# First layer norm's statistics and reciprocal deviations split into three groups (unit 0, unit 1, the rest), with GpSimd's start-up work reordered to match

A Trainium2 kernel in raw Bass, reviewed for correctness before it was run.

## The reference

~~~python
import numpy as np
import jax
import jax.numpy as jnp
def _softmax(x, axis=-1):
    return jax.nn.softmax(x, axis=axis)
def _gelu(x):
    return jax.nn.gelu(x, approximate=True)
def _silu(x):
    return jax.nn.silu(x)
def _sigmoid(x):
    return jax.nn.sigmoid(x)
def _layernorm(x, axis=-1, eps=1e-05):
    m = jnp.mean(x, axis=axis, keepdims=True)
    v = jnp.var(x, axis=axis, keepdims=True)
    return (x - m) / jnp.sqrt(v + eps)
def _scatter_add(tgt, idx, src, axis=0):
    return tgt.at[idx].add(src)
def _segment_sum(src, seg, n):
    return jax.ops.segment_sum(src, seg, n)
kernel_name = 'mk_adaln_d1_jaxref_r8_2c10f5'
def setup_inputs(seed: int=0):
    np.random.seed(seed)
    _w = jnp.asarray
    def _L0_attn_setup():
        import jax, jax.numpy as jnp
        import numpy as np
        import math
        FEATURE_DIM = 16
        NUM_HEADS = 16
        HIDDEN = 128
        HEAD_DIM = HIDDEN // NUM_HEADS
        EPS = 1e-12
        IU, JU = np.triu_indices(FEATURE_DIM, 1)
        RD = math.sqrt(FEATURE_DIM)
        RRD = math.sqrt(RD)
        R2 = math.sqrt(2.0)
        def taylor_feature_map(x):
            x2 = x[..., :, None] * x[..., None, :]
            off = x2[..., IU, JU]
            diag = jnp.square(x)
            ones = jnp.ones_like(x[..., :1])
            return jnp.concatenate([ones, x / RRD, diag / (RD * R2), off / RD], axis=-1)
        key = jax.random.key(seed)
        k0, k1, k2, k3, k4 = jax.random.split(key, 5)
        b, t = (2, 64)
        s = 1.0 / math.sqrt(HIDDEN)
        return {'hidden_states': jax.random.normal(k0, (b, t, HIDDEN), jnp.float32), 'Wq': jax.random.normal(k1, (NUM_HEADS * FEATURE_DIM, HIDDEN), jnp.float32) * s, 'Wk': jax.random.normal(k2, (NUM_HEADS * FEATURE_DIM, HIDDEN), jnp.float32) * s, 'Wv': jax.random.normal(k3, (HIDDEN, HIDDEN), jnp.float32) * s, 'Wo': jax.random.normal(k4, (HIDDEN, HIDDEN), jnp.float32) * s}
    _L0_attn_in = _L0_attn_setup()
    def _L0_ffn_setup():
        import jax, jax.numpy as jnp
        import numpy as np
        CAPACITY_FACTOR = 1.0
        key = jax.random.key(seed)
        ks = jax.random.split(key, 5)
        B, S, D, E, F = (2, 256, 128, 8, 512)
        x = jax.random.normal(ks[0], (B, S, D), dtype=jnp.float32)
        Ws = jax.random.normal(ks[1], (D, E), dtype=jnp.float32) * (1.0 / np.sqrt(D))
        bs = jnp.zeros((E,), dtype=jnp.float32)
        W1 = jax.random.normal(ks[2], (E, D, F), dtype=jnp.float32) * (1.0 / np.sqrt(D))
        b1 = jnp.zeros((E, F), dtype=jnp.float32)
        W2 = jax.random.normal(ks[3], (E, F, D), dtype=jnp.float32) * (1.0 / np.sqrt(F))
        b2 = jnp.zeros((E, D), dtype=jnp.float32)
        return {'x': x, 'Ws': Ws, 'bs': bs, 'W1': W1, 'b1': b1, 'W2': W2, 'b2': b2}
    _L0_ffn_in = _L0_ffn_setup()
    _L0_c = _w((lambda *s: np.random.randn(*s).astype(np.float32) * 0.05)(16, 128))
    _L0_wmod = _w((lambda *s: np.random.randn(*s).astype(np.float32) * 0.05)(128, 6 * 128) * 128 ** (-0.5))
    _d = {'L0_attn_hidden_states': _L0_attn_in['hidden_states'], 'L0_attn_Wq': _L0_attn_in['Wq'], 'L0_attn_Wk': _L0_attn_in['Wk'], 'L0_attn_Wv': _L0_attn_in['Wv'], 'L0_attn_Wo': _L0_attn_in['Wo'], 'L0_ffn_Ws': _L0_ffn_in['Ws'], 'L0_ffn_bs': _L0_ffn_in['bs'], 'L0_ffn_W1': _L0_ffn_in['W1'], 'L0_ffn_b1': _L0_ffn_in['b1'], 'L0_ffn_W2': _L0_ffn_in['W2'], 'L0_ffn_b2': _L0_ffn_in['b2'], 'L0_c': _L0_c, 'L0_wmod': _L0_wmod}
    _x0 = _d['L0_attn_hidden_states']
    _d['L0_attn_hidden_states'] = jax.random.normal(jax.random.fold_in(jax.random.key(seed), 1), (16, 256, 128), dtype=_x0.dtype)
    del _x0
    return _d
def reference(L0_attn_hidden_states, L0_attn_Wq, L0_attn_Wk, L0_attn_Wv, L0_attn_Wo, L0_ffn_Ws, L0_ffn_bs, L0_ffn_W1, L0_ffn_b1, L0_ffn_W2, L0_ffn_b2, L0_c, L0_wmod):
    def _L0_attn_ref(hidden_states, Wq, Wk, Wv, Wo):
        import jax, jax.numpy as jnp
        import numpy as np
        import math
        FEATURE_DIM = 16
        NUM_HEADS = 16
        HIDDEN = 128
        HEAD_DIM = HIDDEN // NUM_HEADS
        EPS = 1e-12
        IU, JU = np.triu_indices(FEATURE_DIM, 1)
        RD = math.sqrt(FEATURE_DIM)
        RRD = math.sqrt(RD)
        R2 = math.sqrt(2.0)
        def taylor_feature_map(x):
            x2 = x[..., :, None] * x[..., None, :]
            off = x2[..., IU, JU]
            diag = jnp.square(x)
            ones = jnp.ones_like(x[..., :1])
            return jnp.concatenate([ones, x / RRD, diag / (RD * R2), off / RD], axis=-1)
        b, t, _ = hidden_states.shape
        q = (hidden_states @ Wq.T).reshape(b, t, NUM_HEADS, FEATURE_DIM).transpose(0, 2, 1, 3)
        k = (hidden_states @ Wk.T).reshape(b, t, NUM_HEADS, FEATURE_DIM).transpose(0, 2, 1, 3)
        v = (hidden_states @ Wv.T).reshape(b, t, NUM_HEADS, HEAD_DIM).transpose(0, 2, 1, 3)
        q = taylor_feature_map(q)
        k = taylor_feature_map(k)
        kv = jnp.cumsum(k[..., None, :] * v[..., :, None], axis=2)
        y = jnp.einsum('bhtD,bhtdD->bhtd', q, kv)
        z = jnp.cumsum(k, axis=2)
        denom = jnp.sum(q * z, axis=-1, keepdims=True) + EPS
        y = y / denom
        y = y.transpose(0, 2, 1, 3).reshape(b, t, NUM_HEADS * HEAD_DIM)
        return y @ Wo.T
    def _L0_ffn_ref(x, Ws, bs, W1, b1, W2, b2):
        import jax, jax.numpy as jnp
        import numpy as np
        CAPACITY_FACTOR = 1.0
        B, S, D = x.shape
        E = Ws.shape[1]
        N = B * S
        k = int(CAPACITY_FACTOR * N / E)
        xf = x.reshape(N, D)
        route_prob = jax.nn.softmax(xf @ Ws + bs, axis=-1).T
        route_vals, routes = jax.lax.top_k(route_prob, k)
        xin = xf[routes]
        h = jax.nn.gelu(jnp.einsum('ekd,edf->ekf', xin, W1) + b1[:, None, :])
        out = jnp.einsum('ekf,efd->ekd', h, W2) + b2[:, None, :]
        out = out * route_vals[..., None]
        final = jnp.zeros((N, D), dtype=x.dtype).at[routes.reshape(-1)].add(out.reshape(-1, D))
        return final.reshape(B, S, D)
    x = L0_attn_hidden_states
    mod = (_silu(L0_c) @ L0_wmod).reshape(L0_c.shape[0], 6, 1, -1)
    sa, ca, ga, sb, cb, gb = (mod[:, 0], mod[:, 1], mod[:, 2], mod[:, 3], mod[:, 4], mod[:, 5])
    ga = (2 * (ga >= 0) - 1) * jnp.maximum(jnp.abs(ga), 0.25)
    gb = (2 * (gb >= 0) - 1) * jnp.maximum(jnp.abs(gb), 0.25)
    h = _layernorm(x, axis=-1) * (1 + ca) + sa
    x = x + ga * _L0_attn_ref(h, L0_attn_Wq, L0_attn_Wk, L0_attn_Wv, L0_attn_Wo)
    h = _layernorm(x, axis=-1) * (1 + cb) + sb
    x = x + gb * _L0_ffn_ref(h, L0_ffn_Ws, L0_ffn_bs, L0_ffn_W1, L0_ffn_b1, L0_ffn_W2, L0_ffn_b2)
    return x
_drawn_inputs = setup_inputs
def setup_inputs(seed=0):
    import zlib
    import numpy as np
    out = dict(_drawn_inputs(seed))
    spreads = {'L0_ffn_bs': (0.0, 0.8), 'L0_ffn_b1': (0.0, 0.8), 'L0_ffn_b2': (0.0, 0.8)}
    factors = {}
    for name, (base, spread) in spreads.items():
        noise = np.random.default_rng([zlib.crc32(name.encode()), seed]).standard_normal(out[name].shape)
        drawn = base * np.exp(spread * noise) if base else spread * noise
        out[name] = jnp.asarray(drawn.astype(out[name].dtype))
    for name, factor in factors.items():
        out[name] = (out[name] * factor).astype(out[name].dtype)
    return out
~~~

## The kernel before

This version passed the check below.

Parts that the change does not touch are left out, as marked.

~~~python
import concourse.bass as bass
from concourse import mybir
from contextlib import ExitStack
def adaln_block_kernel(
    nc: bass.Bass,
    x: bass.AP,
    wqk: bass.AP,
    wv: bass.AP,
    wo: bass.AP,
    ws: bass.AP,
    bs: bass.AP,
    w1: bass.AP,
    b1: bass.AP,
    w2: bass.AP,
    b2: bass.AP,
    c: bass.AP,
    wmod: bass.AP,
    out: bass.AP,
):
    fp32 = mybir.dt.float32
    bf16 = mybir.dt.bfloat16
    i32 = mybir.dt.int32
    u32 = mybir.dt.uint32
    ALU = mybir.AluOpType
    ACT = mybir.ActivationFunctionType
    AX = mybir.AxisListType
    P = 128
    NTOK, D = x.shape
    NB = c.shape[0]
    SEQ = NTOK // NB
    NT = NTOK // P
    HD = 8
    PAIRS = D // HD // 2
    FD = 16
    SECT = 6
    UT = 4
    UTOK = UT * P
    UNITS = NT // UT
    BK = 64
    NE = ws.shape[1]
    F = w1.shape[2]
    FC = F // P
    CAP = NTOK // NE
    CT = CAP // P
    EPS_LN = 1e-5
    EPS_DEN = 2e-12
    ROW = 2 * D + NE
    QPART = [0, 0, 0, 1, 1, 2]
    KPART = [0, 1, 2, 0, 1, 0]
    PARTS = [QPART, KPART, QPART, KPART]
    COL3, COL0, COL1 = 0, 64, 320
    rows = nc.dram_tensor("token_rows", (NTOK, ROW), fp32).ap()
    modrow = nc.dram_tensor("mod_rows", (3, NB * D), fp32).ap()
    ctx = ExitStack()
    with ctx:
        def sb(name, shape, dt):
            return ctx.enter_context(nc.sbuf_tensor(name, shape, dt))
        def sem(name):
            return ctx.enter_context(nc.semaphore(name))
# ... lines 60 to 79 left out
        rstd1 = sb("rstd1", [P, NT], fp32)
        xn1 = sb("xn1", [P, UT, D], fp32)
        h_t = sb("h_t", [P, UTOK], fp32)
        part = [[sb(f"part{b}{n}", [P, UTOK], bf16) for n in range(3)] for b in range(2)]
# ... lines 84 to 88 left out
        HALF = 2 * 16 * UTOK // 2
        wmod_sb = area_f[:, HALF:HALF + 6 * D]
        taken = [HALF + 6 * D]
        def small(n):
            at = taken[0]
            taken[0] += n * D
            v = area_f[0:NB, at:at + n * D]
            return v if n == 1 else v.rearrange("b (n d) -> b n d", n=n)
        c_sb, c_exp, c_den, c_sig, c_silu = (small(1) for _ in range(5))
        mod_sb, g_sign, g_mag, modout = small(6), small(2), small(2), small(4)
# ... lines 99 to 176 left out
        ps = ctx.enter_context(nc.psum_tensor("ps", [P, 8, 512], fp32))
# ... lines 178 to 192 left out
        s_ve1 = sem("ln1_var_eps")
        s_rs1 = sem("ln1_rstd")
        s_xn1 = sem("xn1_ready")
        s_htp = sem("h_t_psum")
# ... lines 197 to 272 left out
        EXP_STEPS = [32, 16, 8, 4, 2, 1]
        QUARTERINGS = 12
        NX = 4
        def wait(eng, s, v):
            if isinstance(v, int) and v <= 0:
                return
            eng.wait_ge(s, v)
# ... lines 280 to 290 left out
        def _(eng):
# ... lines 292 to 295 left out
            xv = x.rearrange("(t p) d -> p t d", p=P)
            eng.dma_start(xall[:, 0:UT, :], xv[:, 0:UT, :]).then_inc(s_x, 16)
            eng.dma_start(wmod_sb, wmod).then_inc(s_mod[10], 16)
            eng.dma_start(wqk_sb[:, :, :], wqk.rearrange("p (g m) -> p g m", g=4)).then_inc(s_wa, 16)
# ... lines 300 to 304 left out
            for n in range(1, NX):
                t0 = UT + (n - 1) * (NT - UT) // (NX - 1)
                t1 = UT + n * (NT - UT) // (NX - 1)
                eng.dma_start(xall[:, t0:t1, :], xv[:, t0:t1, :]).then_inc(s_x, 16)
            eng.wait_ge(s_mod[9], 1)
            for n in range(3):
# ... lines 311 to 334 left out
            eng.wait_ge(s_cb, 2)
            def unit(u, par, first, last):
                if not first:
                    store_x1(u - 1, 0)
                if not last:
                    stacks(4 * u + 4, 1 - par, 0)
                if not first:
                    store_h2(u - 1, 0)
                    store_x1(u - 1, 1)
                if not last:
                    stacks(4 * u + 5, 1 - par, 1)
                if not first:
                    store_h2(u - 1, 1)
                if not last:
                    stacks(4 * u + 6, 1 - par, 2)
                    stacks(4 * u + 7, 1 - par, 3)
            units(eng, unit)
            for bb in range(2):
                store_x1(UNITS - 1, bb)
                store_h2(UNITS - 1, bb)
            eng.wait_ge(s_x1, 2 * UNITS + 1)
            eng.dma_start(w1_sb, w1.rearrange("e p f -> p e f")).then_inc(s_wf, 16)
            eng.wait_ge(s_h2, 2 * UNITS)
            for e in range(NE):
                eng.dma_start(w2_sb[:, e, :, :], w2[e, :, :].rearrange("(k p) d -> p k d", p=P)).then_inc(s_wf, 16)
            eng.wait_ge(s_pte, 1)
            with nc.allow_non_contiguous_dma(reason="eight probabilities a token"):
                eng.dma_start(rows[:, 2 * D:ROW].rearrange("(t p) e -> p t e", p=P), pr_te[:, :, :]).then_inc(s_pro, 16)
        @block.gpsimd
        def _(eng):
            eng.sem_inc(s_x1, 1)
            eng.sem_inc(s_h2c, 1)
            nc.gpsimd.memset(ident[:, :], 0.0).then_inc(s_k0, 1)
            nc.gpsimd.memset(ones_f[:, :], 1.0)
            nc.gpsimd.memset(mask[:, :, :], 1.0).then_inc(s_k0, 1)
            nc.gpsimd.memset(half_neg[:, :], -0.5)
            eng.wait_ge(s_k0, 2)
            nc.gpsimd.affine_select(out=ident[:, :], in_=ident[:, :], compare_op=ALU.not_equal, fill=1.0,
                                    base=0, pattern=[[-1, P]], channel_multiplier=1)
            nc.gpsimd.affine_select(out=mask[:, :, :], in_=mask[:, :, :], compare_op=ALU.is_ge, fill=0.0, base=0,
                                    pattern=[[0, 2], [1, BK]], channel_multiplier=-1).then_inc(s_const, 1)
            for p in range(2):
                nc.gpsimd.memset(v_bd[p][:, :, :, :], 0.0)
            nc.gpsimd.memset(csum[:, :], 0.0).then_inc(s_vz, 1)
            eng.dma_start(b1_sb[:, :, :], b1.rearrange("p (e k) -> p e k", e=NE)).then_inc(s_bias, 16)
            eng.dma_start(b2_sb[:, :, :].rearrange("p e d -> p (e d)"),
                          b2.rearrange("e d -> (e d)").unsqueeze(0).broadcast_to([P, NE * D])).then_inc(s_bias, 16)
            def routing_constants():
                nc.gpsimd.memset(blk[:, :], 0.0)
                nc.gpsimd.memset(upper[:, :], 1.0)
                nc.gpsimd.memset(ones_b[:, :], 1.0)
                nc.gpsimd.memset(not_first[:, :, :], 1.0).then_inc(s_cb, 1)
                eng.wait_ge(s_cb, 1)
                nc.gpsimd.memset(not_first[:, :, 0:1], 0.0)
                nc.gpsimd.affine_select(out=upper[:, :], in_=upper[:, :], compare_op=ALU.is_gt, fill=0.0, base=0,
                                        pattern=[[1, P]], channel_multiplier=-1)
                nc.gpsimd.iota(iota_i[:, 0:1], pattern=[[0, 1]], base=0, channel_multiplier=1).then_inc(s_ci, 1)
                eng.wait_ge(s_ci, 1)
                nc.gpsimd.tensor_copy(iota_p[:, :], iota_i[:, 0:1]).then_inc(s_ci, 1)
                eng.wait_ge(s_ci, 2)
                nc.gpsimd.iota(iota_i, pattern=[[1, 32], [0, NT]], base=0, channel_multiplier=0).then_inc(s_ci, 1)
                eng.wait_ge(s_ci, 3)
                nc.gpsimd.tensor_copy(iota_v[:, :, :].rearrange("p v t -> p (v t)"), iota_i).then_inc(s_ci, 1)
                eng.wait_ge(s_ci, 4)
                nc.gpsimd.iota(iota_i[:, 0:16 * NT], pattern=[[0, 16], [1, NT]], base=0, channel_multiplier=0)\
                    .then_inc(s_ci, 1)
                eng.wait_ge(s_ci, 5)
                nc.gpsimd.tensor_copy(iota_t[:, :, :].rearrange("p v t -> p (v t)"), iota_i[:, 0:16 * NT])\
                    .then_inc(s_cb, 1)
            def rstd(n, s_mo, s_ve, s_rs, mom, vare, rs):
                cols = vare.shape[1]
                eng.wait_ge(s_mo, n + 1)
                alone(eng)
                nc.gpsimd.tensor_scalar(vare, mom[:, :, 1], EPS_LN, None, ALU.add).then_inc(s_ve, 1)
                eng.wait_ge(s_ve, n + 1)
                nc.gpsimd.tensor_tensor(rs, vare, half_neg[:, 0:cols], ALU.pow).then_inc(s_rs, 1)
            def rstd1_of(n):
                t0, t1 = (0, UT) if n == 0 else (UT, NT)
                rstd(n, s_mo1, s_ve1, s_rs1, mom1[:, t0:t1, :], vare1[:, t0:t1], rstd1[:, t0:t1])
            def rstd2_of(v, bb):
                rstd(2 * v + bb, s_mo2, s_ve2, s_rs2, mom2, vare2[:, :], rstd2[:, :])
            def low_part(n, buf):
                eng.wait_ge(s_p2, n + 1)
                nc.gpsimd.tensor_tensor(part[buf][2][:, :], resid[buf][:, :], part[buf][1][:, :], ALU.subtract)\
                    .then_inc(s_p3, 1)
            def residual_add(v, bb):
                eng.wait_ge(s_x1o[bb], 16 * v + 16)
                eng.wait_ge(s_ga, 2 * v + bb + 1)
                t0 = v * UT + 2 * bb
                nc.gpsimd.tensor_tensor(x1[bb][:, :, :], gated[:, :, :], xall[:, bass.ds(t0, 2), :], ALU.add)\
                    .then_inc(s_x1, 1)
            def modulate2(v, bb):
                eng.wait_ge(s_h2o[bb], 16 * v + 16)
                n = 2 * v + bb
                eng.wait_ge(s_xn2, n + 1)
                b = v * 2 + bb
                nc.gpsimd.tensor_tensor(h2c[:, :, :], xn2[:, :, :],
                                        cb_sb[:, bass.ds(b, 1), :].broadcast_to([P, 2, D]), ALU.mult).then_inc(s_h2c, 1)
                eng.wait_ge(s_h2c, n + 2)
                nc.gpsimd.tensor_tensor(h2[bb][:, :, :], h2c[:, :, :],
                                        sb_sb[:, bass.ds(b, 1), :].broadcast_to([P, 2, D]), ALU.add).then_inc(s_h2, 1)
            rstd1_of(0)
            for gi in range(4):
                low_part(gi, gi % 2)
            rstd1_of(1)
            eng.wait_ge(s_mod[9], 1)
            eng.dma_start(rows[:, D:2 * D].rearrange("(b n) d -> b n d", b=NB),
                          modout[:, 3, :].unsqueeze(1).broadcast_to([NB, SEQ, D])).then_inc(s_gbrow, 16)
            routing_constants()
            eng.wait_ge(s_bc, 48)
            eng.wait_ge(s_x, 16 * NX)
            def unit(u, par, first, last):
                if not first:
                    low_part(4 * u + 3, 1)
                    residual_add(u - 1, 0)
                if not last:
                    low_part(4 * u + 4, 0)
                if not first:
                    rstd2_of(u - 1, 0)
                    modulate2(u - 1, 0)
                    residual_add(u - 1, 1)
                if not last:
                    low_part(4 * u + 5, 1)
                if not first:
                    rstd2_of(u - 1, 1)
                    modulate2(u - 1, 1)
                if not last:
                    low_part(4 * u + 6, 0)
            units(eng, unit)
            for bb in range(2):
                residual_add(UNITS - 1, bb)
                rstd2_of(UNITS - 1, bb)
                modulate2(UNITS - 1, bb)
            def gather(e):
                eng.wait_ge(s_idx, e + 1)
                if e >= 4:
                    eng.wait_ge(s_o, e - 3)
                for j in range(CT):
                    eng.indirect_dma_start(out=xg[e % 4][:, j, :], out_offset=None, in_=rows[:, :],
                                           in_offset=bass.IndirectOffsetOnAxis(ap=idx[:, e, j:j + 1].bitcast(u32), axis=0))\
                       .then_inc(s_xg[e % 4], 16)
            def scatter(e):
                eng.wait_ge(s_o, e + 1)
                if e:
                    eng.wait_ge(s_sc, 16 * CT * e)
                for j in range(CT):
                    eng.indirect_dma_start(out=out[:, :],
                                           out_offset=bass.IndirectOffsetOnAxis(ap=idx[:, e, j:j + 1].bitcast(u32), axis=0),
                                           in_=o_sb[e % 2][:, j, :], in_offset=None, compute_op=ALU.add)\
                       .then_inc(s_sc, 16)
            for bb in range(2):
                eng.wait_ge(s_x1o[bb], 16 * UNITS + 16)
                eng.wait_ge(s_h2o[bb], 16 * UNITS + 16)
            eng.wait_ge(s_gbrow, 16)
            eng.wait_ge(s_pro, 16)
            for e in range(3):
                gather(e)
            for e in range(NE):
                if e + 3 < NE:
                    gather(e + 3)
                scatter(e)
            eng.wait_ge(s_sc, 16 * CT * NE)
        @block.scalar
        def _(eng):
            eng.wait_ge(s_c, 16)
            nc.scalar.activation(c_exp[:, :], c_sb[:, :], ACT.Exp, scale=-1.0).then_inc(s_mod[0], 1)
            def high_part_of(u, gi):
                n = 4 * u + gi
                wait(eng, s_stk[gi % 2], (u * 2 + gi // 2) * 16 * SECT)
                eng.wait_ge(s_qkp, n + 1)
                nc.scalar.activation(part[gi % 2][0][:, :], ps[:, B_FR, :], ACT.Copy).then_inc(s_p1, 1)
            def middle_part(n, buf):
                eng.wait_ge(s_re, n + 1)
                nc.scalar.activation(part[buf][1][:, :], resid[buf][:, :], ACT.Copy).then_inc(s_p2, 1)
            def modulate1(u):
                eng.wait_ge(s_htp, u + 1)
                for bb in range(2):
                    b = u * 2 + bb
                    k = nc.scalar.activation(h_t[:, bb * SEQ:(bb + 1) * SEQ], ps[:, B_FR, bb * SEQ:(bb + 1) * SEQ],
                                             ACT.Identity, scale=ca_t[:, bass.ds(b, 1)], bias=sa_t[:, bass.ds(b, 1)])
                k.then_inc(s_ht, 1)
            def v_even(u, par):
                eng.wait_ge(s_vp, u + 1)
                nc.scalar.activation(v_bd[par][0:BK, :, :, 0:HD].rearrange("p j r d -> p (j r) d"),
                                     ps[0:BK, B_FR, :].rearrange("p (a d) -> p a d", d=HD), ACT.Copy).then_inc(s_va, 1)
            def square(Q, sp, half):
                eng.wait_ge(s_scA, 2 * Q + half + 1)
                wait(eng, s_pv, Q - 1)
                nc.scalar.activation(wgt[sp][:, 2 * half:2 * half + 2, :], ps[:, 2 * half:2 * half + 2, :],
                                     ACT.Square, scale=0.25, bias=1.0).then_inc(s_sqA, 1)
            def square2(Q, sp):
                eng.wait_ge(s_scB, Q + 1)
                nc.scalar.activation(wgt2[sp][:, :, :], ps[:, B_S2, :].rearrange("p (c q) -> p c q", c=4),
                                     ACT.Square, scale=0.25, bias=1.0).then_inc(s_sqB, 1)
            def y_copy(v, bb):
# ... lines 530 to 541 left out
            for gi in range(2, 4):
                high_part_of(0, gi)
                middle_part(gi, gi % 2)
            def unit(u, par, first, last):
                for s in range(4):
                    Q = u * 4 + s
                    square(Q, s % 2, 0)
                    if (s == 0 and not first) or (s > 0 and not last):
                        middle_part(4 * u + s + 3, (s + 1) % 2)
                    if s >= 2 and not first:
                        h2_copy(u - 1, s - 2)
                    if s == 2 and not last:
                        v_even(u + 1, 1 - par)
                    square(Q, s % 2, 1)
                    square2(Q, s % 2)
                    if s < 2 and not first:
                        y_copy(u - 1, s)
                    if s == 0 and not last:
                        modulate1(u + 1)
                    if not last:
                        high_part_of(u + 1, s)
            units(eng, unit)
            for bb in range(2):
                y_copy(UNITS - 1, bb)
            for bb in range(2):
                h2_copy(UNITS - 1, bb)
            eng.wait_ge(s_cb, 2)
            eng.wait_ge(s_sh, 1)
            nc.scalar.activation(ex[:, :, :], sh[:, :, :], ACT.Exp).then_inc(s_ex, 1)
            eng.wait_ge(s_pr, 1)
            nc.scalar.activation(pr_te[:, :, :].rearrange("p t e -> p e t"), pr[:, :, :], ACT.Copy).then_inc(s_pte, 1)
            for e in range(NE):
                eng.wait_ge(s_ohh, e + 1)
                nc.scalar.activation(oh_hi[:, e, 0, :, :].rearrange("p v t -> p (v t)"),
                                     oh_hi[:, e, 1, :, :].rearrange("p v t -> p (v t)"), ACT.Copy,
                                     scale=iota_p[:, 0:1]).then_inc(s_ohp, 1)
            for g in range(2):
                eng.wait_ge(s_ixp, g + 1)
                nc.scalar.activation(idx_p[:, 4 * g:4 * g + 4, :],
                                     ps[:, 4 + g, 0:P].rearrange("p (e a v) -> p e a v", e=4, a=2)[:, :, 0, :],
                                     ACT.Copy).then_inc(s_ixc, 1)
            eng.wait_ge(s_bias, 32)
            for e in range(NE):
                for k in range(FC):
                    eng.wait_ge(s_h1, FC * e + k + 1)
                    nc.scalar.activation(g_sb[:, k, :], ps[:, k, :], ACT.Gelu_apprx_tanh, bias=b1_sb[:, e, k:k + 1])\
                        .then_inc(s_g, 1)
        @block.vector
        def _(eng):
            eng.sem_inc(s_lg, 1)
            eng.wait_ge(s_mod[0], 1)
            nc.vector.tensor_scalar(c_den[:, :], c_exp[:, :], 1.0, None, ALU.add).then_inc(s_mod[1], 1)
            eng.wait_ge(s_mod[1], 1)
            nc.vector.reciprocal(c_sig[:, :], c_den[:, :]).then_inc(s_mod[2], 1)
            eng.wait_ge(s_mod[2], 1)
            nc.vector.tensor_tensor(c_silu[:, :], c_sb[:, :], c_sig[:, :], ALU.mult).then_inc(s_mod[3], 1)
            def moments1(n, t0, t1):
                for t in range(t0, t1):
                    k = nc.vector.bn_stats(stats1[:, t, :], xall[:, t, :])
                k.then_inc(s_st1, 1)
                eng.wait_ge(s_st1, n + 1)
                alone(eng)
                for t in range(t0, t1):
                    k = nc.vector.bn_aggr(mom1[:, t, :], stats1[:, t, :])
                k.then_inc(s_mo1, 1)
            def normalise1(u):
                eng.wait_ge(s_rs1, 1 if isinstance(u, int) and u == 0 else 2)
                wait(eng, s_htp, u)
                for t in range(UT):
                    k = nc.vector.tensor_scalar(xn1[:, t, :],
                                                xall[:, bass.ds(u * UT + t, 1), :].rearrange("p o d -> p (o d)"),
                                                mom1[:, bass.ds(u * UT + t, 1), 0:1].rearrange("p o d -> p (o d)"),
                                                rstd1[:, bass.ds(u * UT + t, 1)], ALU.subtract, ALU.mult)
                k.then_inc(s_xn1, 1)
            def residual(n, buf):
                eng.wait_ge(s_p1, n + 1)
                wait(eng, s_p3, n - 1)
                nc.vector.tensor_tensor(resid[buf][:, :], ps[:, B_FR, :], part[buf][0][:, :], ALU.subtract)\
                    .then_inc(s_re, 1)
            def v_odd(u, par):
                eng.wait_ge(s_vp, u + 1)
                nc.vector.tensor_copy(v_bd[par][BK:P, :, :, HD + 1:2 * HD + 1].rearrange("p j r d -> p (j r) d"),
                                      ps[BK:P, B_FR, :].rearrange("p (a d) -> p a d", d=HD)).then_inc(s_vb, 1)
            def mask_half(Q, sp, half):
                eng.wait_ge(s_sqA, 2 * Q + half + 1)
                w = wgt[sp][:, 2 * half:2 * half + 2, :]
                m2 = mask[:, :, :].rearrange("p a q -> p (a q)").unsqueeze(1).broadcast_to([P, 2, 2 * BK])
                m1 = mask[:, 0:1, :].broadcast_to([P, 2, BK])
                d = w[:, :, COL3:COL3 + 2 * BK]
                nc.vector.scalar_tensor_tensor(d, d, 1.0, m2, ALU.add, ALU.mult)
                d = w[:, :, COL1:COL1 + BK]
                nc.vector.scalar_tensor_tensor(d, d, 1.0, m1, ALU.add, ALU.mult).then_inc(s_mk, 1)
            def mask_2(Q, sp):
                eng.wait_ge(s_sqB, Q + 1)
                d = wgt2[sp][:, :, 0:BK]
                nc.vector.scalar_tensor_tensor(d, d, 1.0, mask[:, 0:1, :].broadcast_to([P, 4, BK]), ALU.add, ALU.mult)\
                    .then_inc(s_mk, 1)
            def y_out(Q, bb, qd):
                eng.wait_ge(s_pv, Q + 1)
                nc.vector.tensor_copy(csum[:, 1:4], ps[:, B_PV, SEQ:SEQ + 3]).then_inc(s_cs, 1)
                eng.wait_ge(s_cs, Q + 1)
                nc.vector.tensor_tensor(y_t[:, bb, qd, :].rearrange("p (i q) -> p i q", i=4),
                                        ps[:, B_PV, 0:SEQ].rearrange("p (i q) -> p i q", i=4),
                                        csum[:, :].unsqueeze(2).broadcast_to([P, 4, BK]), ALU.add).then_inc(s_yt, 1)
            def y_norm(v, bb):
                n = 2 * v + bb
                tok = ps[:, B_PO, :].rearrange("p (g r) -> p g r", g=16)
                eng.wait_ge(s_ya, n + 1)
                nc.vector.tensor_scalar(den[:, :, :], tok[:, :, HD:2 * HD + 2:HD + 1], EPS_DEN, None, ALU.add)\
                    .then_inc(s_den, 1)
                eng.wait_ge(s_den, n + 1)
                nc.vector.reciprocal(rec[:, :, :], den[:, :, :]).then_inc(s_rec, 1)
                eng.wait_ge(s_rec, n + 1)
                nc.vector.tensor_tensor(y_tok[:, :, :].rearrange("p t (g a d) -> p (t g) a d", a=2, d=HD),
                                        tok[:, :, 0:2 * HD + 2].rearrange("p g (a d) -> p g a d", a=2)[:, :, :, 0:HD],
                                        rec[:, :, :].unsqueeze(3).broadcast_to([P, 16, 2, HD]), ALU.mult)\
                    .then_inc(s_yn, 1)
            def gate(v, bb):
                eng.wait_ge(s_at, 2 * v + bb + 1)
                eng.wait_ge(s_x1, 2 * v + bb + 1)
                nc.vector.tensor_tensor(gated[:, :, :], ps[:, B_PO, SEQ:2 * SEQ].rearrange("p (t d) -> p t d", t=2),
                                        ga_sb[:, bass.ds(v * 2 + bb, 1), :].broadcast_to([P, 2, D]), ALU.mult)\
                    .then_inc(s_ga, 1)
            def moments2(v, bb):
                n = 2 * v + bb
                eng.wait_ge(s_x1, n + 2)
                for t in range(2):
                    k = nc.vector.bn_stats(stats2[:, t, :], x1[bb][:, t, :])
                k.then_inc(s_st2, 1)
                eng.wait_ge(s_st2, n + 1)
                alone(eng)
                for t in range(2):
                    k = nc.vector.bn_aggr(mom2[:, t, :], stats2[:, t, :])
                k.then_inc(s_mo2, 1)
            def normalise2(v, bb):
                n = 2 * v + bb
                eng.wait_ge(s_rs2, n + 1)
                eng.wait_ge(s_h2c, n + 1)
                for t in range(2):
                    k = nc.vector.tensor_scalar(xn2[:, t, :], x1[bb][:, t, :], mom2[:, t, 0:1], rstd2[:, t:t + 1],
                                                ALU.subtract, ALU.mult)
                k.then_inc(s_xn2, 1)
            def logits(v, bb):
                eng.wait_ge(s_lgp, 2 * v + bb + 1)
                nc.vector.tensor_tensor(lg[:, :, bass.ds(v * UT + 2 * bb, 2)],
                                        ps[:, B_PO, SEQ:SEQ + 2 * NE].rearrange("p (t e) -> p e t", t=2),
                                        bs_sb[:, :].unsqueeze(2).broadcast_to([P, NE, 2]), ALU.add).then_inc(s_lg, 1)
            eng.wait_ge(s_x, 16)
            moments1(0, 0, UT)
            eng.wait_ge(s_const, 1)
            nc.vector.tensor_copy(mask[BK:P, :, :], mask[0:BK, :, :])
            eng.wait_ge(s_mod[4], 1)
            nc.vector.tensor_copy(c_t[:, :], ps[:, 0, 0:NB]).then_inc(s_mod[5], 1)
            eng.wait_ge(s_mod[6], 1)
            nc.vector.tensor_scalar(ca_t[:, :], ps[:, 3, 0:NB], 1.0, None, ALU.add)
            nc.vector.tensor_copy(sa_t[:, :], ps[:, 3, NB:2 * NB]).then_inc(s_mod[11], 1)
            normalise1(0)
            eng.wait_ge(s_vz, 1)
            for p in range(2):
                nc.vector.memset(v_bd[p][0:BK, :, :, HD:HD + 1], 1.0)
                k = nc.vector.memset(v_bd[p][BK:P, :, :, 2 * HD + 1:2 * HD + 2], 1.0)
            k.then_inc(s_vinit, 1)
            nc.vector.tensor_copy(mod_sb[:, :, :].rearrange("b n d -> b (n d)")[:, 0:512], ps[0:NB, 1, :])
            nc.vector.tensor_copy(mod_sb[:, :, :].rearrange("b n d -> b (n d)")[:, 512:768], ps[0:NB, 2, 0:256])\
                .then_inc(s_mod[7], 1)
            eng.wait_ge(s_mod[7], 1)
            g = mod_sb[:, 2:6:3, :]
            nc.vector.tensor_scalar(g_sign[:, :, :], g, 0.0, 2.0, ALU.is_ge, ALU.mult)
            nc.vector.scalar_tensor_tensor(g_mag[:, :, :], g, -1.0, g, ALU.mult, ALU.max).then_inc(s_mod[8], 1)
            eng.wait_ge(s_mod[8], 1)
            nc.vector.tensor_scalar(g_mag[:, :, :], g_mag[:, :, :], 0.25, None, ALU.max).then_inc(s_mod[8], 1)
            eng.wait_ge(s_mod[8], 2)
            nc.vector.scalar_tensor_tensor(modout[:, 0:4:3, :], g_sign[:, :, :], 1.0, g_mag[:, :, :],
                                           ALU.subtract, ALU.mult)
            nc.vector.tensor_scalar(modout[:, 1, :], mod_sb[:, 4, :], 1.0, None, ALU.add)
            nc.vector.tensor_copy(modout[:, 2, :], mod_sb[:, 3, :]).then_inc(s_mod[9], 1)
            for gi in range(2):
                residual(gi, gi % 2)
            eng.wait_ge(s_vinit, 1)
            v_odd(0, 0)
            eng.wait_ge(s_x, 16 * NX)
            moments1(1, UT, NT)
            for gi in range(2, 4):
                residual(gi, gi % 2)
            eng.wait_ge(s_bc, 48)
            def unit(u, par, first, last):
                for s in range(4):
                    Q = u * 4 + s
                    mask_half(Q, s % 2, 0)
                    if s < 2 and not first:
                        y_norm(u - 1, s)
                    if s in (1, 2) and not first:
                        moments2(u - 1, s - 1)
                    if s == 2 and not last:
                        v_odd(u + 1, 1 - par)
                    mask_half(Q, s % 2, 1)
                    if s == 0 and not last:
                        normalise1(u + 1)
                    mask_2(Q, s % 2)
                    if s >= 2 and not first:
                        logits(u - 1, s - 2)
                    if s in (1, 2) and not first:
                        normalise2(u - 1, s - 1)
                    if not (first and s == 0):
                        y_out(Q - 1, (s - 1) % 2, ((s - 1) % 4) // 2)
                    if s < 2 and not first:
                        gate(u - 1, s)
                    if not last:
                        residual(4 * u + 4 + s, s % 2)
            units(eng, unit)
            eng.wait_ge(s_cb, 1)
            for q in range(4):
                k = nc.vector.memset(blk[32 * q:32 * q + 32, 32 * q:32 * q + 32], 1.0)
            k.then_inc(s_blk, 1)
            v = UNITS - 1
            y_norm(v, 0)
            y_out(4 * UNITS - 1, 1, 1)
            gate(v, 0)
            y_norm(v, 1)
            moments2(v, 0)
            gate(v, 1)
            normalise2(v, 0)
            moments2(v, 1)
            logits(v, 0)
            normalise2(v, 1)
            logits(v, 1)
            done = [0]
            def link(ins):
                done[0] += 1
                ins.then_inc(s_r, 1)
                eng.wait_ge(s_r, done[0])
            eng.wait_ge(s_lg, 2 * UNITS + 1)
            link(nc.vector.tensor_reduce(mx[:, :], lg[:, :, :].rearrange("p e t -> p t e"), AX.X, ALU.max))
            nc.vector.tensor_tensor(sh[:, :, :], lg[:, :, :], mx[:, :].unsqueeze(1).broadcast_to([P, NE, NT]),
                                    ALU.subtract).then_inc(s_sh, 1)
            eng.wait_ge(s_ex, 1)
            link(nc.vector.tensor_reduce(sm[:, :], ex[:, :, :].rearrange("p e t -> p t e"), AX.X, ALU.add))
            link(nc.vector.reciprocal(rsm[:, :], sm[:, :]))
            nc.vector.tensor_tensor(pr[:, :, :], ex[:, :, :], rsm[:, :].unsqueeze(1).broadcast_to([P, NE, NT]),
                                    ALU.mult).then_inc(s_pr, 1)
            nc.vector.memset(cand[:, :], 2.0 ** -63)
            eng.wait_ge(s_ptp, 1)
            link(nc.vector.tensor_copy(p_t[:, :, :], ps[:, 0, 0:2 * P].rearrange("p (h q) -> p h q", h=2)))
            def compare():
                for h in range(2):
                    k = nc.vector.tensor_scalar(hit[:, h, :], p_t[:, h, :], cand[:, h:h + 1], 0.0, ALU.is_ge, ALU.add,
                                                accum_out=cnt[:, h:h + 1])
                k.then_inc(s_cmp, 1)
# ... lines 790 to 796 left out
            NEXP = len(EXP_STEPS) + 1
# ... lines 798 to 905 left out
        def _(eng):
            mm = nc.tensor.matmul
            tr = nc.tensor.transpose
            def to_h_t(u):
                eng.wait_ge(s_xn1, u + 1)
                wait(eng, s_re, 4 * u)
                for t in range(UT):
                    k = tr(ps[:, B_FR, t * P:(t + 1) * P], xn1[:, t, :], ident[:, :])
                k.then_inc(s_htp, 1)
# ... lines 915 to 928 left out
            def scores(Q, par, bb, pair, key, bank, col):
                t0 = bb * SEQ
                for hh in range(2):
                    head = 2 * pair + hh
                    k = mm(ps[BK * hh:BK * hh + BK, bank, col:col + SEQ - key * BK],
                           ks[par][:, head, t0 + key * BK:t0 + (key + 1) * BK],
                           qs[par][:, head, t0 + key * BK:t0 + SEQ], start=True, stop=True)
                return k
            def scores_half(Q, par, bb, qd, half):
# ... lines 938 to 1013 left out
            def unit(u, par, first, last):
                for s in range(4):
                    Q = u * 4 + s
                    bb, qd = s % 2, s // 2
                    if qd == 0:
                        for b in range(2):
                            eng.wait_ge(s_stk[b], (u * 2 + 1) * 16 * SECT)
                    else:
                        for b in range(2):
                            eng.wait_ge(s_stk[b], (u * 2 + 2) * 16 * SECT)
                    scores_half(Q, par, bb, qd, 0)
                    if s < 2 and not first:
                        to_y_token(u - 1, s)
                    if s >= 2 and not first:
                        to_h2_t(u - 1, s - 2, 2 * u)
                    if s == 2 and not last:
                        project_v(u + 1)
                    scores_half(Q, par, bb, qd, 1)
                    scores_2(Q, par, bb, qd)
                    if s > 0:
                        weighted(Q - 1, par, (s - 1) % 2, (s - 1) % 2, (s - 1) // 2)
                    elif not first:
                        weighted(Q - 1, 1 - par, 1, 1, 1)
                    if s < 2 and not first:
                        to_y_d(u - 1, s)
                    if s >= 2 and not first:
                        route(u - 1, s - 2)
                    if s == 0 and not last:
                        to_h_t(u + 1)
                    if s > 0 and not last:
                        project(u + 1, s)
                    if s < 2 and not first:
                        project_out(u - 1, s)
                    if s == 0 and not last:
                        project(u + 1, 0)
            units(eng, unit)
# ... lines 1050 to 1113 left out
def kernel(L0_attn_hidden_states, L0_attn_Wq, L0_attn_Wk, L0_attn_Wv, L0_attn_Wo, L0_ffn_Ws, L0_ffn_bs, L0_ffn_W1,
# ... lines 1115 to 1134 left out
    for name, v in ins.items():
        v = np.ascontiguousarray(v)
        arrays[f"in_{name}"] = v
        args.append(nc.dram_tensor(f"in_{name}", v.shape, _mybir.dt.from_np(v.dtype), kind="ExternalInput").ap())
    args.append(nc.dram_tensor("out_y", (nb * seq, d), _mybir.dt.float32, kind="ExternalOutput").ap())
# ... lines 1140 to 1143 left out
~~~

## The change

The start-up path took the first norm's moments in two pieces, the second covering all 28 remaining token tiles, so unit 1 could not be normalised until the whole of it had gone through GpSimd. The change cuts the work into three pieces and computes unit 1's reciprocal deviation early. The routing constants are built while GpSimd would otherwise wait for the later low parts, and the last piece is deferred to the end of the first unit. `normalise1` waits for the piece that covers its unit, or for all three inside the runtime loop.

~~~diff
--- before.py
+++ after.py
@@ -408,9 +408,9 @@
                 nc.gpsimd.tensor_scalar(vare, mom[:, :, 1], EPS_LN, None, ALU.add).then_inc(s_ve, 1)
                 eng.wait_ge(s_ve, n + 1)
                 nc.gpsimd.tensor_tensor(rs, vare, half_neg[:, 0:cols], ALU.pow).then_inc(s_rs, 1)
             def rstd1_of(n):
-                t0, t1 = (0, UT) if n == 0 else (UT, NT)
+                t0, t1 = ((0, UT), (UT, 2 * UT), (2 * UT, NT))[n]
                 rstd(n, s_mo1, s_ve1, s_rs1, mom1[:, t0:t1, :], vare1[:, t0:t1], rstd1[:, t0:t1])
             def rstd2_of(v, bb):
                 rstd(2 * v + bb, s_mo2, s_ve2, s_rs2, mom2, vare2[:, :], rstd2[:, :])
             def low_part(n, buf):
@@ -433,15 +433,17 @@
                 eng.wait_ge(s_h2c, n + 2)
                 nc.gpsimd.tensor_tensor(h2[bb][:, :, :], h2c[:, :, :],
                                         sb_sb[:, bass.ds(b, 1), :].broadcast_to([P, 2, D]), ALU.add).then_inc(s_h2, 1)
             rstd1_of(0)
-            for gi in range(4):
+            for gi in range(2):
                 low_part(gi, gi % 2)
             rstd1_of(1)
+            routing_constants()
+            for gi in range(2, 4):
+                low_part(gi, gi % 2)
             eng.wait_ge(s_mod[9], 1)
             eng.dma_start(rows[:, D:2 * D].rearrange("(b n) d -> b n d", b=NB),
                           modout[:, 3, :].unsqueeze(1).broadcast_to([NB, SEQ, D])).then_inc(s_gbrow, 16)
-            routing_constants()
             eng.wait_ge(s_bc, 48)
             eng.wait_ge(s_x, 16 * NX)
             def unit(u, par, first, last):
                 if not first:
@@ -459,8 +461,10 @@
                     rstd2_of(u - 1, 1)
                     modulate2(u - 1, 1)
                 if not last:
                     low_part(4 * u + 6, 0)
+                if first:
+                    rstd1_of(2)
             units(eng, unit)
             for bb in range(2):
                 residual_add(UNITS - 1, bb)
                 rstd2_of(UNITS - 1, bb)
@@ -604,9 +608,9 @@
                 for t in range(t0, t1):
                     k = nc.vector.bn_aggr(mom1[:, t, :], stats1[:, t, :])
                 k.then_inc(s_mo1, 1)
             def normalise1(u):
-                eng.wait_ge(s_rs1, 1 if isinstance(u, int) and u == 0 else 2)
+                eng.wait_ge(s_rs1, u + 1 if isinstance(u, int) else 3)
                 wait(eng, s_htp, u)
                 for t in range(UT):
                     k = nc.vector.tensor_scalar(xn1[:, t, :],
                                                 xall[:, bass.ds(u * UT + t, 1), :].rearrange("p o d -> p (o d)"),
@@ -719,9 +723,10 @@
                 residual(gi, gi % 2)
             eng.wait_ge(s_vinit, 1)
             v_odd(0, 0)
             eng.wait_ge(s_x, 16 * NX)
-            moments1(1, UT, NT)
+            moments1(1, UT, 2 * UT)
+            moments1(2, 2 * UT, NT)
             for gi in range(2, 4):
                 residual(gi, gi % 2)
             eng.wait_ge(s_bc, 48)
             def unit(u, par, first, last):
~~~

## The check

The check is the build for the chip, then a run in the instruction-level simulator with its race detector on. The run must end, and the outputs must be finite and agree with the reference within bounds. The ways it can end:

A. it passes
B. a data race: two accesses to the same memory (SBUF, PSUM or DRAM) that nothing orders, a PSUM bank conflict among them
C. a semaphore race: a wait that different increments can meet, or an increment or clear that is not ordered with a wait and can change what the wait sees
D. deadlock or hang: instructions wait on each other for ever, whether the build finds the cycle, the simulator stops, or the run times out
E. NaN or inf turns up in an output or on the way
F. wrong values: finite, but they differ from the reference by more than the check allows
G. a read of memory that was never written or still holds another tile's data, or an access out of bounds
H. the build refuses the kernel: no space, an operand or instruction that the hardware rules do not allow, or a check of the builder such as low-precision accumulation
I. the chip stops the program with an error

## The review, before the run

Sizes: NTOK = 4096, NT = 32, UT = 4, UNITS = 8. The three pieces are tiles 0..3, 4..7 and 8..31.

**Counts.** Vector calls `moments1` with n = 0, 1, 2, so `s_st1` and `s_mo1` end at 3. GpSimd calls `rstd1_of` once each for 0, 1 and 2. The last call sits under `if first:`, so `s_ve1` and `s_rs1` also end at 3. Each of these semaphores has one incrementing engine and rising thresholds, so no wait can be met by the wrong increment.

**`normalise1` threshold.** `u + 1 if isinstance(u, int) else 3` gives 1 for the prologue and 2 for the call from unit 0. It gives 3 for a loop variable. An integer u of 3 or more would wait for 4 and hang. `units` is not shown, but `wait`'s integer test, `bass.ds` and the `first`/`last` flags point to unit 0 and unit 7 peeled around a runtime loop. Unit 7 is `last` and never calls `normalise1`. If unit 0 were passed as a runtime value, it would wait for 3 too early and hang; `wait(eng, s_pv, Q - 1)` at Q = 0 needs an integer there.

**Deadlock at start-up.** GpSimd now blocks in `rstd1_of(1)` after low parts 0 and 1. Vector reaches `moments1(1, ...)` after `residual(0)`, `residual(1)` and `v_odd(0, 0)`, none of which needs low part 2. `residual(2)` and `residual(3)` need `s_p3` at 1 and 2, which low parts 0 and 1 supply. `routing_constants` waits only on `s_cb` and `s_ci`, which GpSimd raises itself.

**Deadlock in unit 0.** `rstd1_of(2)` follows `low_part(6)`. It needs `s_mo1` at 3, raised before Vector enters the units. `low_part(6)` needs `residual(6)`, which Vector issues at s = 2 of unit 0. Vector's first wait for 3 is in unit 1, after `residual(7)`, which needs only `s_p3` at 6. There is no cycle.

**New overlaps.**
- While GpSimd reads `mom1[:, 4:8, 1]`, Vector may write `mom1` tiles 8..31. The read ends at element 15 of the partition and the write starts at 16.
- While GpSimd writes `rstd1` columns 8..31, Vector may read columns 4..7 with a static index. These are disjoint.
- Runtime-indexed reads of `rstd1` start only after `s_rs1` reaches 3.
- The same waits cover `mom1` as a scalar operand, because `s_rs1` at n + 1 implies `s_mo1` at n + 1.
- `vare1` is ordered by `s_ve1`, which the Trainium skill's GPSIMD page requires between dependent Pool instructions that cross cores.
- `half_neg[:, 0:cols]` is used with 24 columns at most; it was 28 before.

**Place deserving least trust: the earlier `routing_constants`.** `iota_i` is passed bare, like the view `wmod_sb`, and Sync waits for `s_cb` at 2 before its unit loop. It therefore probably lies in the second stack half, where `wmod_sb` and the modulation scratch also live. The routine no longer follows `eng.wait_ge(s_mod[9], 1)`. It does still follow `s_mo1` at 2, which Vector raises after every modulation instruction in its own order. Reads of `wmod_sb`, `c_sb` and `mod_sb` are therefore finished.

`modout[:, 3, :]` was being read by an in-flight DMA while the old routine ran, so `iota_i` cannot overlap it. An overlap with only the other `modout` rows, or a constant sharing space with `stats1`, would now be exposed. Neither layout is natural, but the declarations are hidden.

**Stack reuse.** The broadcast DMA of `modout` is now issued after `s_cb` reaches 2. `stacks(4, ...)` needs `low_part(4)`, which still follows that issue. Completion was never implied by `s_cb`, so the earlier version needed `s_gbrow` or an equivalent, and that is unchanged. Any `stats1` in that area would also be finished, since `residual(4)` follows `moments1(2)` on Vector.

**Numerics and build.** The operations, operands and dtypes are the same. The slices are in range, and no memory is added.

Chances: A 87%, B 5%, C 1%, D 4%, E 0.5%, F 1%, G 0.5%, H 0.5%, I 0.5%.

Forecast: A

## The result

The version passed the check.

## Which parts matter

Each of these was run through the same check:

- the change without its part at lines 412 to 412 (from `t0, t1 = (0, UT) if n == 0 else (UT, NT)`) of the kernel before: read memory that it had not written, or went out of bounds ("RuntimeError: Attempt to read data for sbuf tensor mom1 (id: 23) accessed memory that's partially uninitialized")
- the change without its part at lines 437 to 440 (from `for gi in range(4):`) of the kernel before: deadlocked ("DeadlockException: Deadlock detected! / simulate(): machine quiescent with 10 timeline(s) still parked — deadlock: /   core 0 I-106: parked on SemWait { wait: SyncWait { sync_type: semaphore, id: 172, ant_name: Some("routing_consts_ready"), wait_mode: sem_ge_imm, wait_value: Some(2), wait_reg: None }, receive_overhead_ns: 0 }")
- the change without its part at lines 608 to 608 (from `eng.wait_ge(s_rs1, 1 if isinstance(u, int) and u == 0 else 2)`) of the kernel before: failed with a data race ("RaceCondition: Single-core race (core 0) / READ(rstd1) without proper synchronization with prior op WRITE(rstd1) which is Pool instruction #42, but this READ is only synchronized with Pool instructions through #39. / Prior Instruction I-392 :  PL TensorTensor wait:S[ln1_var_eps]>=3 out=[dt.float32@rstd1_set+8:[[32, 128], [1, 24]]] in=[dt.float32@vare1_set+8:[[32, 128], [1, 24]], dt.float32@half_neg_set:[[32, 128], [1, 24]]] op=AluOpType.pow  update:S[ln1_rstd]++1")

## Why

The change holds because each of the three pieces has its own value on `s_st1`, `s_mo1`, `s_ve1` and `s_rs1`, and each consumer waits for the value of the piece it reads. The three runs with a part left out fail where that match is broken or a call goes missing.

**Group bounds.** The new `t0, t1 = ((0, UT), (UT, 2 * UT), (2 * UT, NT))[n]` gives GpSimd the same tile ranges as Vector's `moments1` calls. With the old bounds, the call for n = 1 reads `mom1` for tiles 4 to 31. Its wait for `s_mo1` at 2 covers only the tiles up to 7. The run without this line stopped on `mom1` as "partially uninitialized". That wait proves two pieces written, not all.

**Who may read `rstd1`.** The new wait is `eng.wait_ge(s_rs1, u + 1 if isinstance(u, int) else 3)`. Under the old wait, every call except the one for integer 0 waits for 2. That is enough for unit 1, but not for the columns written by the third piece. The run without this line raced a read of `rstd1` against the Pool write `rstd1_set+8` of 24 columns, whose own wait is `S[ln1_var_eps]>=3`. That write is the third piece, tiles 8 to 31. The message does not print the reader's operand, so the loop trip of the read is not settled.

**The third piece comes late but in time.** GpSimd's `rstd1_of(2)` stands after `low_part(4 * u + 6, 0)` in the first unit. Vector's `normalise1(1)` stands before `residual(4)` in that unit and waits for `s_rs1` only at 2, so it gets past. Had it waited for 3, it would park before `residual(4)`. GpSimd's low parts 4 to 6 stand before `rstd1_of(2)`, and low part 4 hangs on `residual(4)` through Scalar's `middle_part`. Neither side could move. That version was not run.

**Shape of the loop.** `units` is left out above. Since the version ended, unit 0 must reach `normalise1` with an integer, and no integer of 3 or more can be passed, because `s_rs1` stops at 3.

**Start-up order.** `rstd1_of(1)` needs `s_mo1` at 2. Vector reaches that after `residual(0)`, `residual(1)` and `v_odd(0, 0)`, none of which needs low part 2 or 3. So the wait closes no cycle.

The run without the part at 437 to 440 says little about this order. That part also holds the new `routing_constants()` call, while the old call was still deleted, so nothing built the constants. In code order, Sync's `eng.wait_ge(s_cb, 2)` stands before its units, and Scalar has the same wait after its own. The visible raises of `s_cb` are inside the uncalled routine on GpSimd. The report shows a wait for 2 on `routing_consts_ready`, which fits these lines. It does not show which engine I-106 belongs to.

**Disjoint columns.** GpSimd's read of `mom1` for tiles 4 to 7 may run beside Vector's write of tiles 8 to 31; the two are disjoint, and the race detector accepted this. The static reads of `rstd1` columns 4 to 7 do not meet the write of columns 8 to 31. `rstd1_of(2)` stands behind `low_part(6)`, which needs `residual(6)`, and Vector issues that after `normalise1(1)`; Tensor's `to_h_t(1)` also waits for `s_xn1` at 2 ahead of unit 1's projections.

**Not settled.** No run leaves out the split of `moments1`, the deferred `rstd1_of(2)` or the removal of the old call alone. The placement of `iota_i` is left out above; the pass shows that moving its writer earlier did no harm in the simulator, not which line protects it. Whether the start-up became faster is not shown.

## On a chip

The pass leaves open the chip's own timing between Vector and GpSimd in the new overlaps; the one on `mom1` touches disjoint tiles, and the memory used by the earlier `routing_constants` is left out above. The added `moments1` call keeps `eng.wait_ge(s_st1, n + 1)` between `bn_stats` and `bn_aggr`; the Trainium skill page "VectorE: DVE Perf Modes" states that same-engine order alone does not make such a read safe on trn2. Nothing shown covers how closely `ALU.pow` on the chip matches the simulator.

## The review in hindsight

The forecast was right. The deciding step was to take the three pieces as tiles 0 to 3, 4 to 7 and 8 to 31 and to match each wait with the piece it covers. Two runs with a part left out broke exactly that match: the group bounds and the `normalise1` threshold. The review also saw that an integer 0 had to reach unit 0, and that a wait for 3 there would hang.

The place it trusted least, the earlier `routing_constants`, did not fail. Its doubt about shared memory rested on declarations that are left out above, and it said so.

Two steps were loose. The review listed static reads of `rstd1` columns 4 to 7 beside the write of columns 8 to 31; the columns are disjoint as it said, but the write also waits behind `low_part(6)` and so comes after those reads. The review tied the `s_ve1` wait to the rule for Pool instructions that cross cores. The add into `vare1` and the `pow` that reads it work on the same partitions, so each core reads what it wrote itself and that rule does not decide the case. The wait is there, so the conclusion stands.

## What to carry to other kernels

When one producer step is split into more pieces, redo three things together: the range each piece covers, the threshold of every consumer, and the place where the last piece is issued. A range or a threshold left over from the old split can let the consumer run too early, as the uninitialised read (old range) and the race (old threshold) above show. When a call is moved, check that exactly one copy remains on every path, since the signals inside it vanish with it. Read a failure from a left-out part by what the remaining code does; here the deadlock came from a missing call and is no test of the new order.
